# A change to a kernel

A Trainium2 kernel in raw Bass. Each change is traced through the code before it is run; then its result is given, and at the end why.

## The inputs

The reference program's inputs, by name, type and shape:

~~~text
x: float32 [2, 2048, 512]
cond_1024: float32 [2, 512]
L0_cond_Wx: float32 [512, 512]
L0_cond_Wh: float32 [512, 512]
L0_cond_b: float32 [512]
L0_ffn_w1: float32 [2048, 512]
L0_ffn_b1: float32 [2048]
L0_ffn_w2: float32 [512, 2048]
L0_ffn_b2: float32 [512]
~~~

## The kernel

This version passes the check below. Parts that the changes do not touch are left out, as marked.

~~~python
from contextlib import ExitStack
import concourse.bass as bass
from concourse import mybir
ALU = mybir.AluOpType
ACT = mybir.ActivationFunctionType
F32 = mybir.dt.float32
BF16 = mybir.dt.bfloat16
F16 = mybir.dt.float16
U16 = mybir.dt.uint16
I16 = mybir.dt.int16
I32 = mybir.dt.int32
AX_X = mybir.AxisListType.X
AX_XY = mybir.AxisListType.XY
P = 128
BATCH, T, D, F = 2, 2048, 512, 2048
KT = D // P
FT = F // P
COLS = P
CHUNKS = COLS // BATCH
STEPS = T // CHUNKS
SEAM = COLS - BATCH
GUESS = 20
FIXED = 12
# ... lines 24 to 26 left out
WH_SCALE = 256.0
SEAM_TOL = 2.0 ** -17
GTOK = 512
NTOK = BATCH * T
GROUPS = NTOK // GTOK
SLOTS_PER_GROUP = GTOK // COLS
FIRST_GROUP = (STEPS - GUESS) // SLOTS_PER_GROUP
assert FIRST_GROUP * SLOTS_PER_GROUP == STEPS - GUESS == FIXED
X_ORDER = tuple((i + FIRST_GROUP) % GROUPS for i in range(GROUPS))
HALF = GTOK // 2
# ... lines 37 to 40 left out
def guess_of(n):
    step = STEPS - GUESS + (n - GUESS_FROM) // 2
# ... lines 43 to 56 stand in the diff
PAIRS = FT // 2
LAST_TURN = GROUPS - 1
UNCHECKED = 2
ACC_RING = 4
LATE = HELD[0]
SCALED_PAIRS = (GROUPS - 1) * PAIRS + LATE // 2
EPS = 1e-8
ROUND = 1.5 * 2.0 ** 23
ACT_MAX = 255.0
# ... lines 66 to 75 stand in the diff
IDLE_BANK = 7
SPARE_BANK, HIDDEN_BANK = 4, 5
STAT_LINKS = 6
def rnn_ffn_program(nc, xT, h0T, wx, wh, bT, w1, b1T, w2, b2T, ident, yT):
    with ExitStack() as ctx:
        def sb(name, shape, dt):
            return ctx.enter_context(nc.sbuf_tensor(name, shape, dt))
# ... lines 83 to 89 stand in the diff
            return area if dtype == F32 else area.bitcast(dtype)
        xw_words = STEPS * KT * COLS
        xw_area = part(0, xw_words)
        xw = xw_area.rearrange("p (s k c) -> p s k c", s=STEPS, k=KT)
        q_words = GROUPS * KT * GTOK // 2
# ... lines 95 to 111 left out
        idle_in = part(after_fixed + 3584, GTOK // 2, BF16)
        seam_diff = part(after_fixed + 3584, 512).rearrange("p (k c) -> p k c", k=KT)
        keep_words = FT * GTOK
        keep_at = xw_words + D - keep_words
        assert keep_at + KEPT * keep_words == work + keep_words
# ... lines 117 to 134 stand in the diff
        w2t = sb("w2t", [P, FT, D], F16)
        w1_ints = w2t
        x_done = x_in[:, X_ORDER[2]:X_ORDER[2] + 2]
# ... lines 138 to 143 stand in the diff
            return last_keep[:, last_at(f):last_at(f) + 2, :]
        spill = nc.dram_tensor("spill", (SPILL, P, keep_words), F32, kind="Internal").ap()
# ... lines 146 to 149 left out
        b2_sb = sb("b2_sb", [P, KT], F32)
# ... lines 151 to 154 left out
        w2_scale = sb("w2_scale", [P, KT], F32)
        w2_inv = sb("w2_inv", [P, KT], F32)
# ... lines 157 to 167 left out
        s_hid = sb("s_hid", [P, 1], F32)
        s_hid_inv = sb("s_hid_inv", [P, 1], F32)
        s1 = sb("s1", [P, FT], F32)
        s1_inv = sb("s1_inv", [P, FT], F32)
        s1_bits = sb("s1_bits", [P, FT], F32)
        late_max = sb("late_max", [P, FT - LATE], F32)
        hid_parts = sb("hid_parts", [P, SCALED_PAIRS + FT - LATE], F32)
        bq1 = sb("bq1", [P, FT], F32)
        t1 = sb("t1", [P, FT], F32)
        scale1 = sb("scale1", [P, FT], F32)
        bias1 = sb("bias1", [P, FT], F32)
        s2 = sb("s2", [P, KT], F32)
        s2_inv = sb("s2_inv", [P, KT], F32)
        s2_bits = sb("s2_bits", [P, KT], F32)
        bq2 = sb("bq2", [P, KT], F32)
        t2 = sb("t2", [P, KT], F32)
        bank = ctx.enter_context(nc.psum_tensor("bank", [P, 8, 512], F32))
# ... lines 185 to 199 left out
        w2_turned = sem("w2_turned")
# ... lines 201 to 240 left out
        acc_ready = sem("acc_ready")
        half_ready = sem("half_ready")
        acc_seen = sem("acc_seen")
        acc_kept = sem("acc_kept")
        spare_kept = sem("spare_kept")
        kept_seen = sem("kept_seen")
        spilled = [sem(f"spilled{n}") for n in range(QUARTERS)]
        fetched = [sem(f"fetched{n}") for n in range(QUARTERS)]
        hid_ready = sem("hid_ready")
        hid_turned = sem("hid_turned")
        hid_row = sem("hid_row")
# ... lines 252 to 271 stand in the diff
        def load_flag(engine):
            return engine.value_load(redo_flag[:, :], min_val=0, max_val=P)
        def while_seams_differ(engine, flag, repair, then=lambda: None):
            with engine.If(flag != 0):
                with engine.Fori(1, CHUNKS) as r:
# ... lines 277 to 293 left out
        def xw_part(i, r, t):
            first = X_ORDER[i] * SLOTS_PER_GROUP + t * (SLOTS_PER_GROUP // 2)
# ... lines 296 to 298 left out
        def _(sp):
# ... lines 300 to 335 left out
            for i in range(KT):
                nc.sync.dma_start_transpose(w2t[:, :, i * P:(i + 1) * P],
                                            w2_ints[:, i, :]).then_inc(w2_turned, 16)
            piece = keep_words // QUARTERS
            per = PAIRS // QUARTERS
            for s, g in enumerate(SPILLED):
                for n in range(QUARTERS):
                    sp.wait_ge(acc_kept, ACC_RING + s * PAIRS + (n + 1) * per)
                    if s > 0:
                        sp.wait_ge(spilled[n], 16 * s)
                    at = STORED_AT[g] * keep_words + n * piece
# ... lines 347 to 354 stand in the diff
                        sp.wait_ge(fetched[n], 16 * s)
# ... lines 356 to 381 stand in the diff
            nc.gpsimd.dma_start(b1_sb[:, :], b1T).then_inc(b12_in, 16)
            nc.gpsimd.dma_start(b2_sb[:, :], b2T).then_inc(b12_in, 16)
            nc.gpsimd.memset(ones[:, :], 1.0).then_inc(ones_set, 1)
            nc.gpsimd.memset(ones_col[:, :], 1.0).then_inc(ones_set, 1)
            def x_sums(i):
# ... lines 387 to 394 left out
                nc.gpsimd.tensor_tensor(x_sum(i, 1), x_part(i, 0, 1), x_part(i, 0, 0),
                                        ALU.subtract).then_inc(x_sums_ready, 1)
                pool.wait_ge(x_sums_ready, done + 1)
                nc.gpsimd.tensor_tensor(x_sum(i, 3), x_part(i, 1, 1), x_part(i, 0, 1),
                                        ALU.subtract).then_inc(x_sums_ready, 1)
                nc.gpsimd.tensor_tensor(x_sum(i, 2), x_part(i, 1, 1), x_sum(i, 1),
                                        ALU.subtract).then_inc(x_sums_ready, 1)
                pool.wait_ge(x_sums_ready, done + 3)
                nc.gpsimd.tensor_tensor(x_sum(i, 4), x_part(i, 1, 0), x_sum(i, 2),
# ... lines 404 to 422 stand in the diff
            pe.wait_ge(idle_set, 1)
            idle_products(IDLE_START, 7, idle_in[:, 0:P], idle_in)
            def half_product(n, at, weights, x_half, first=False):
                for k in range(2):
                    for j in range(2):
                        mm = nc.tensor.matmul(bank[:, at, j * HALF:(j + 1) * HALF],
                                              weights[:, k, j * P:(j + 1) * P], x_half[:, k, :],
                                              start=(first and j == 0 and k == 0), stop=(k == 1),
                                              skip_group_check=True)
# ... lines 432 to 587 left out
            for t in range(1, FIXED + 1):
                fix_step(t)
            pe.wait_ge(w2_turned, 16 * KT)
            def keep_going(n, at=IDLE_BANK):
                idle_products(n, at, w1t[:, 0, 0:P], w1t[:, 0, 0:GTOK])
            pe.wait_ge(fixed_ready, 2 * (FIXED - 1))
            keep_going(IDLE_STATES[0])
            spread_stat(0, lambda: keep_going(IDLE_STATES[1]))
            keep_going(IDLE_STATES[2])
            count_seams(0, 3)
            def first_pair(states_in, pair, made, by_k=False, last=False):
                tiles = [(f, k) for f in (2 * pair, 2 * pair + 1) for k in range(KT)]
                if by_k:
                    tiles.sort(key=lambda t: t[1])
                for f, k in tiles:
                    if by_k and f == 0:
                        pe.wait_ge(q_ready, k + 1)
                    mm = nc.tensor.matmul(bank[:, f % 8, :], w1t[:, k, f * P:(f + 1) * P],
# ... lines 606 to 642 left out
            pe.wait_ge(acc_kept, all_kept - 1)
            pe.wait_ge(hid_ready, 1)
            nc.tensor.transpose(bank[0:1, HIDDEN_BANK, 0:P], s_hid[:, :], id32[:, :]).then_inc(
# ... lines 646 to 648 left out
            nc.tensor.matmul(bank[:, HIDDEN_BANK, P:P + 1], ones[:, :], stat_row[:, 0:1], start=True,
                             stop=True).then_inc(hid_spread, 1)
# ... lines 651 to 696 stand in the diff
            for k in range(KT):
                nc.scalar.dma_start(x_in[:, X_ORDER[0], k, :], x0_v[k]).then_inc(x0_in[k], 16)
            act.wait_ge(small_in, 32)
            def keep_direct(j):
                act.wait_ge(xw_acc, j + 1)
                first = X_ORDER[0] * SLOTS_PER_GROUP
                nc.scalar.activation(xw[:, first:first + SLOTS_PER_GROUP, j, :],
                                     bank[:, j, :].rearrange("p (s c) -> p s c", c=COLS),
                                     ACT.Identity, bias=b_sb[:, j:j + 1]).then_inc(xw_kept, 1)
# ... lines 706 to 862 left out
            for turn, g in enumerate(TURNS[:-1]):
# ... lines 864 to 869 left out
                for pair in range(PAIRS):
# ... lines 871 to 873 left out
                    if staged and pair % (PAIRS // QUARTERS) == 0:
                        act.wait_ge(spilled[pair * QUARTERS // PAIRS], (staged[-1] + 1) * 16)
                    f = 2 * pair
                    keep_pair(keep[:, at, f:f + 2, :], f)
            for pair in range(PAIRS):
                f = 2 * pair
                if f not in HELD:
                    act.wait_ge(acc_ready, (GROUPS - 1) * PAIRS + pair + 1)
                    if f > HELD[-1]:
                        act.wait_ge(acc_seen, pair - HELD[0] // 2 + 1)
# ... lines 884 to 922 stand in the diff
                ins.then_inc(link, 1)
                dve.wait_ge(link, value)
            nc.vector.memset(idle_in, 0.0).then_inc(idle_set, 1)
            dve.sem_inc(w_in_free, 2)
            W_LINKS = 6
            def begin_integers(g, scales, inverses, absmax, first, n):
                par = g % 2
                dve.wait_ge(w_landed[par], g * 8 + (16 - 8 * par))
                src = w_in[:, par, :].rearrange("p (a d) -> p a d", a=n)
                cols = slice(first, first + n)
# ... lines 933 to 938 left out
                for a in range(n):
                    last = nc.vector.tensor_scalar(src[:, a, :], src[:, a, :],
# ... lines 941 to 1167 left out
            def chain(ins):
                count[0] += 1
                linked(ins, sc_link, count[0])
            def bias_steps(b, s_inv, t):
                chain(nc.vector.tensor_tensor(t[:, :], b[:, :], s_inv[:, :], ALU.mult))
                chain(nc.vector.tensor_scalar(t[:, :], t[:, :], ROUND, None, ALU.add))
                chain(nc.vector.tensor_scalar(t[:, :], t[:, :], ROUND, None, ALU.subtract))
            def quantised_bias(bq, b, s, t):
                chain(nc.vector.tensor_tensor(t[:, :], t[:, :], s[:, :], ALU.mult))
                chain(nc.vector.tensor_tensor(t[:, :], t[:, :], b[:, :], ALU.subtract))
                chain(nc.vector.tensor_tensor(bq[:, :], b[:, :], t[:, :], ALU.add))
            def early_scales():
# ... lines 1180 to 1185 left out
                dve.sem_inc(sums_scale_ready, 1)
            early_scales()
            def quantise(turn):
                states_of = group_states(TURNS[turn])
                for k in range(KT):
                    out = q_ints[:, Q_SLOT[TURNS[turn]], k, :].rearrange("p (s c) -> p s c", c=COLS)
                    last = nc.vector.tensor_scalar(out, states_of[:, k], s_in_inv[:, :], 0.0,
                                                   ALU.mult, ALU.max)
                last.then_inc(q_ready, 1)
# ... lines 1195 to 1203 stand in the diff
                    source = last_pair(f) if g == LAST else keep[:, STORED_AT[g], f:f + 2, :]
                    nc.vector.tensor_reduce(hid_parts[:, columns:columns + 1], source, AX_XY,
                                            ALU.max).then_inc(kept_seen, 1)
                    columns += 1
            for f, width in ((LATE, 2), (LATE + 2, 2), (LATE + 4, 2), (LATE + 6, 1), (LATE + 7, 1)):
                if f == FT - 2:
                    dve.wait_ge(half_ready, 1)
                else:
                    dve.wait_ge(acc_ready, (GROUPS - 1) * PAIRS + f // 2 + 1)
                last = nc.vector.tensor_reduce(late_max[:, f - LATE:f - LATE + width],
# ... lines 1214 to 1217 left out
            dve.wait_ge(acc_seen, PAIRS - HELD[0] // 2)
# ... lines 1219 to 1222 left out
            nc.vector.tensor_reduce(s_hid[:, :], hid_parts[:, :], AX_X, ALU.max).then_inc(hid_ready, 1)
            dve.wait_ge(hid_turned, 1)
            nc.vector.tensor_reduce(stat_row[:, 0:1], bank[0:1, HIDDEN_BANK, 0:P], AX_X,
                                    ALU.max).then_inc(hid_row, 1)
            dve.wait_ge(hid_spread, 1)
# ... lines 1228 to 1293 stand in the diff
    from concourse.bass_utils import run_bass_kernel_spmd
# ... lines 1295 to 1297 left out
    def by_partition(a, tiles):
# ... lines 1299 to 1320 left out
~~~

## The check

Each version is built for the chip and then run in the instruction-level simulator with its race detector on. The run must end, and the outputs must be finite and agree with the reference within bounds. A version can fail by a data race, a semaphore race, a deadlock, NaN or inf, wrong values, a read of memory that it has not written, or a refusal by the build. The simulator fills memory that was never written with NaN and refuses most reads of bytes that still belong to an earlier tile. The race detector takes semaphore waits and drains, with what follows from them, as order. Queue order serves between TensorE's matmuls and transposes, except in the row-tile case below; on another engine it does not order a compute instruction's write after an earlier compute instruction's read, whatever the distance. It also counts as data races, when nothing orders them, two engines on one PSUM bank and 32-partition quadrant, reads included; two matmuls from different row tiles of one tiling mode into one bank and quadrant; and two Pool instructions in which different Q7 cores both read or both write the same 16 partitions, the cores being counted from each operand's start partition. A wait on an engine's compute instruction covers its earlier compute instructions. Most reads of SBUF or PSUM bytes last written under another tensor's name are refused, padding included.

## Change 1, to the kernel above

~~~diff
--- before.py
+++ after.py
@@ -43,14 +43,15 @@
     return step if n >= GUESS_FROM and (n - GUESS_FROM) % 2 == 0 and step < STEPS else None
 KEPT, SPILL = 4, 3
 LAST = 4
-HELD = (8, 9, 10, 11)
-PLACE = {0: 0, 1: 1, 2: 2, 3: 3, 5: 0, 6: 1, 7: 2}
+HELD = (8, 9)
+PLACE = {0: 0, 1: 1, 2: 2, 3: 3, 5: 1, 6: 2, 7: 3}
 SPILLED = (5, 6, 7)
 TURNS = (5, 6, 7, 3, 0, 1, 2, LAST)
 def tokens(g):
     return (g + FIRST_GROUP) % GROUPS
 STORED_AT = {5: 0, 6: 3, 7: 0, 3: 3, 0: 0, 1: 1, 2: 2}
-Q_SLOT = (0, 1, 2, 3, 6, 5, 4, 7)
+Q_SLOT = (0, 1, 2, 3, 7, 5, 4, 6)
+FREE_SLOTS = (Q_SLOT[TURNS[0]], Q_SLOT[TURNS[1]])
 AHEAD = 2
 assert GROUPS == KEPT + SPILL + 1
 QUARTERS = 4
@@ -66,10 +67,13 @@
 W_MIN, W_MAX = -128.0, 127.0
 LOWEST = -1.0e30
 BITS_UNIT = 2.0 ** -24
-HQ_RING = 8
-OWN = (0, 4, 8, 12)
-Y_RING = KT
-TOGETHER = 3
+ORDER = (LAST, 0, 1, 2, 3, 5, 6, 7)
+SIGN_BIT = 32768.0
+Y_SUM, Y_CROSS = 6, 7
+QUARTER = FT // 2 * HALF // 2
+RING_WORDS = 2560
+def y_chain(o):
+    return 4 + o % 2
 IDLE_START = 7
 IDLE_STATES = (5, 2, 1)
 IDLE_HIDDEN = (4, 1, 3)
@@ -83,7 +87,7 @@
         def sem(name):
             return ctx.enter_context(nc.semaphore(name))
         arena_words = (STEPS * KT * COLS + (1 + STEPS) * D + FT * GTOK
-                       + HQ_RING * GTOK // 2 + GTOK)
+                       + RING_WORDS)
         arena = sb("arena", [P, arena_words], F32)
         def part(at, words, dtype=F32):
             area = arena[:, at:at + words]
@@ -117,18 +121,15 @@
         keep_flat = part(keep_at, KEPT * keep_words)
         keep = keep_flat.rearrange("p (g f t) -> p g f t", g=KEPT, f=FT)
         rings = work + keep_words
-        hidden = part(rings, HQ_RING * GTOK // 2, U16).rearrange("p (r t) -> p r t", r=HQ_RING)
-        hq = part(rings, HQ_RING * GTOK // 2, F16).rearrange("p (r t) -> p r t", r=HQ_RING)
         q_first_ints = part(rings, KT * GTOK // 2, U16).rearrange("p (k t) -> p k t", k=KT)
         q_first = part(rings, KT * GTOK // 2, F16).rearrange("p (k t) -> p k t", k=KT)
-        u_own = part(rings + HQ_RING * GTOK // 2, GTOK, I16).rearrange(
-            "p (r t) -> p r t", r=2)
         last_tiles = FT - len(HELD)
         last_keep = part(0, last_tiles * GTOK).rearrange("p (f t) -> p f t", f=last_tiles)
-        xb = part(last_tiles * GTOK, KT * GTOK).rearrange("p (k t) -> p k t", k=KT)
-        y_scaled = part((last_tiles + KT) * GTOK, GTOK)
-        assert (last_tiles + KT + 1) * GTOK <= keep_at
         assert Q_SLOT[LAST] * KT * GTOK // 2 >= last_tiles * GTOK
+        xb_at = 6144
+        xb = part(xb_at, KT * GTOK).rearrange("p (k t) -> p k t", k=KT)
+        spare_at = xb_at + KT * GTOK
+        assert spare_at + 512 <= keep_at
         w1_words = sb("w1_words", [P, KT * F // 2], F32)
         w1t = w1_words[:, :].bitcast(F16).rearrange("p (k f) -> p k f", k=KT)
         wx_sums = w1_words[:, 0:4 * 2 * HALF].rearrange("p (i k n) -> p i k n", i=4, k=2)
@@ -138,6 +139,46 @@
         assert X_ORDER[3] == X_ORDER[2] + 1
         w2_ints = x_done.bitcast(F16).rearrange("p g k t -> p (g k t)").rearrange(
             "p (i f) -> p i f", i=KT)
+        w2_sum1 = part(rings, QUARTER, F16).rearrange("p (k n) -> p k n", k=8)
+        w2_sum2 = part(rings + QUARTER, QUARTER, F16).rearrange("p (k n) -> p k n", k=8)
+        w2_sum4 = [part(at, QUARTER // 2, F16).rearrange("p (k n) -> p k n", k=4)
+                   for at in (rings + 2 * QUARTER, spare_at)]
+        signs = part(FREE_SLOTS[0] * KT * GTOK // 2, QUARTER, U16).rearrange("p (k n) -> p k n", k=8)
+        negated = part(FREE_SLOTS[1] * KT * GTOK // 2, QUARTER, F16).rearrange("p (k n) -> p k n", k=8)
+        def w2_part(c, r):
+            return w2t[:, 8 * c:8 * c + 8, r * HALF:(r + 1) * HALF]
+        def w2_weights(n, k, j):
+            cols = slice(j * P, (j + 1) * P)
+            if n == 3:
+                return w2_sum4[k // 4][:, k % 4, cols]
+            return {1: w2_part(0, 0), 2: w2_part(1, 0), 4: w2_part(1, 1), 5: w2_sum1, 6: w2_sum2,
+                    7: w2_part(0, 1)}[n][:, k, cols]
+        def own_slot(n, words):
+            return w1_words[:, n * QUARTER:n * QUARTER + words]
+        def quarter_area(o, c, t):
+            if o % 2 == 0:
+                slot = {(0, 0): 0, (0, 1): 1, (1, 0): 2, (1, 1): 3} if o == 0 else {
+                    (0, 0): 1, (0, 1): 3, (1, 0): 0, (1, 1): 2}
+                return own_slot(slot[c, t], QUARTER)
+            return part({(0, 0): 3072, (1, 0): 4096, (0, 1): 5120, (1, 1): keep_at + 3072}[c, t],
+                        QUARTER)
+        def quarter(o, c, t, dtype=U16):
+            return quarter_area(o, c, t).bitcast(dtype).rearrange("p (f t) -> p f t", t=HALF)
+        def quarter_sum(o, n):
+            if n == 3:
+                return quarter(o, 0, 1, F16)
+            at = (0 if o % 2 == 0 else keep_at) + (1, 2, 4).index(n) * QUARTER
+            return part(at, QUARTER, F16).rearrange("p (f t) -> p f t", t=HALF)
+        def y_sums(o, r):
+            if o == 0:
+                area = own_slot((0, 2)[r], QUARTER)
+            else:
+                area = part(keep_at + 4096 + (2 * r + 1 - o % 2) * QUARTER, QUARTER)
+            return area.rearrange("p (d t) -> p d t", d=2)
+        def y_part(o, r, t):
+            return y_sums(o, r)[:, :, t * HALF:(t + 1) * HALF]
+        def half_tokens(t):
+            return slice(t * HALF, (t + 1) * HALF)
         def last_at(f):
             return f if f < HELD[0] else f - len(HELD)
         def last_pair(f):
@@ -252,20 +293,32 @@
         hid_spread = sem("hid_spread")
         sums_scale_ready = sem("sums_scale_ready")
         scales1_ready = sem("scales1_ready")
+        w2_summed = sem("w2_summed")
+        w2_masked = sem("w2_masked")
+        w2_encoded = sem("w2_encoded")
+        held_scales = sem("held_scales")
+        s2_link = sem("s2_link")
         scales2_ready = sem("scales2_ready")
-        relu_ready = sem("relu_ready")
-        own_rounded = sem("own_rounded")
-        own_ready = sem("own_ready")
-        hq_used = sem("hq_used")
-        y_acc = sem("y_acc")
-        y_half = sem("y_half")
-        y_ready = sem("y_ready")
-        xb_landed = [sem(f"xb_landed{k}") for k in range(KT)]
-        xb_begun = sem("xb_begun")
-        xb_ready = sem("xb_ready")
-        y_stored = [sem(f"y_stored{k}") for k in range(KT)]
+        b00_half = sem("b00_half")
+        b10_part = sem("b10_part")
+        b_made = {ct: sem(f"b{ct[0]}{ct[1]}_made") for ct in ((0, 0), (0, 1), (1, 0), (1, 1))}
+        t_made = {n: sem(f"t{n}_made") for n in range(1, 5)}
+        y_product = {n: sem(f"y_product{n}") for n in range(1, 8)}
+        y_kept_p1 = sem("y_kept_p1")
+        y_kept_p16 = sem("y_kept_p16")
+        y_kept_p167 = sem("y_kept_p167")
+        y_added_00 = sem("y_added_00")
+        y_added_01 = sem("y_added_01")
+        y_added_11 = sem("y_added_11")
+        y_made_10 = sem("y_made_10")
+        x_back = [sem(f"x_back{r}") for r in range(2)]
+        y_whole = [sem(f"y_whole{r}") for r in range(2)]
+        x_added = sem("x_added")
+        y_stored = [sem(f"y_stored{r}") for r in range(2)]
+        last_stored = sem("last_stored")
         xT_v = xT.rearrange("(k p) (g t) -> g p k t", p=P, t=GTOK)
-        yT_v = yT.rearrange("(k p) (g t) -> g k p t", p=P, t=GTOK)
+        xTr_v = xT.rearrange("(r d p) (g t) -> g r p d t", r=2, p=P, t=GTOK)
+        yTr_v = yT.rearrange("(r d p) (g t) -> g r p d t", r=2, p=P, t=GTOK)
         xTk_v = xT.rearrange("(k p) (g t) -> g k p t", p=P, t=GTOK)
         w1_v = w1.rearrange("(i a p) d -> i p a d", a=4, p=P)
         w2_v = w2.rearrange("(i p) f -> i p f", p=P)
@@ -347,8 +400,8 @@
                     nc.sync.dma_start(spill[s, :, n * piece:(n + 1) * piece],
                                       keep_flat[:, at:at + piece]).then_inc(spilled[n], 16)
             def fetch(s, quarters):
-                sp.wait_ge(relu_ready, (s + 1) * (PAIRS - len(OWN)))
-                sp.wait_ge(own_ready, (s + 1) * len(OWN))
+                for made in b_made.values():
+                    sp.wait_ge(made, s + 3)
                 for n in quarters:
                     sp.wait_ge(spilled[n], 16 * SPILL)
                     if s > 0:
@@ -356,26 +409,44 @@
                     at = PLACE[SPILLED[s]] * keep_words + n * piece
                     nc.sync.dma_start(keep_flat[:, at:at + piece],
                                       spill[s, :, n * piece:(n + 1) * piece]).then_inc(fetched[n], 16)
-            def store(g):
-                for d in range(KT):
-                    sp.wait_ge(y_ready, Y_RING + g * KT + d + 1)
-                    nc.sync.dma_start(yT_v[tokens(g), d], xb[:, d]).then_inc(y_stored[d], 16)
-            def load_again(g):
-                for d in range(KT):
-                    sp.wait_ge(y_stored[d], g * 16)
-                    nc.sync.dma_start(xb[:, d], xTk_v[tokens(g), d]).then_inc(xb_landed[d], 16)
+            def load_again(o, r):
+                if o == 1:
+                    sp.wait_ge(y_stored[r], 16)
+                nc.sync.dma_start(xb[:, 2 * r:2 * r + 2], xTr_v[tokens(ORDER[o]), r]).then_inc(
+                    x_back[r], 16)
+            def store(o, r):
+                sp.wait_ge(y_whole[r], o + 1)
+                source = xb[:, 2 * r:2 * r + 2] if o == 0 else y_sums(o, r)
+                nc.sync.dma_start(yTr_v[tokens(ORDER[o]), r], source).then_inc(y_stored[r], 16)
+            FETCHES = {(0, 0): ((0, (0, 1)),), (1, 1): ((0, (2,)),), (1, 0): ((0, (3,)), (1, (0,))),
+                       (2, 1): ((1, (1,)),), (2, 0): ((1, (2, 3)),), (3, 1): ((2, (0,)),),
+                       (3, 0): ((2, (1,)),), (4, 1): ((2, (2,)),), (4, 0): ((2, (3,)),)}
             sp.wait_ge(acc_ready, GROUPS * PAIRS)
-            for d in range(KT):
-                nc.sync.dma_start(xb[:, d], xTk_v[tokens(0), d]).then_inc(xb_landed[d], 16)
-            for g in range(2 * SPILL):
-                store(g)
-                load_again(g + 1)
-                fetch(g // 2, (0, 1) if g % 2 == 0 else (2, 3))
-            store(GROUPS - 2)
-            load_again(GROUPS - 1)
-            store(GROUPS - 1)
-            for d in range(KT):
-                sp.wait_ge(y_stored[d], 16 * GROUPS)
+            load_again(0, 1)
+            for ct in ((1, 0), (1, 1)):
+                sp.wait_ge(b_made[ct], 1)
+            load_again(0, 0)
+            for o in range(GROUPS - 1):
+                for r in (1, 0):
+                    store(o, r)
+                    load_again(o + 1, r)
+                    for s, quarters in FETCHES.get((o, r), ()):
+                        fetch(s, quarters)
+            o = GROUPS - 1
+            def store_quarter(r, t, source):
+                nc.sync.dma_start(yTr_v[tokens(ORDER[o]), r][:, :, half_tokens(t)], source).then_inc(
+                    last_stored, 16)
+            sp.wait_ge(y_added_11, o + 1)
+            store_quarter(1, 1, y_part(o, 1, 1))
+            sp.wait_ge(y_added_00, o + 1)
+            store_quarter(0, 0, y_part(o, 0, 0))
+            sp.wait_ge(y_made_10, o + 1)
+            store_quarter(1, 0, xb[:, 2:4, half_tokens(0)])
+            sp.wait_ge(y_added_01, o + 1)
+            store_quarter(0, 1, y_part(o, 0, 1))
+            for r in range(2):
+                sp.wait_ge(y_stored[r], 16 * (GROUPS - 1))
+            sp.wait_ge(last_stored, 64)
         @block.gpsimd
         def _(pool):
             nc.gpsimd.dma_start(states[:, 0, :, 0:BATCH], h0T).then_inc(h0_in, 16)
@@ -404,19 +475,67 @@
                                         ALU.subtract).then_inc(x_sums_ready, 1)
             for i in range(1, GROUPS):
                 x_sums(i)
-            pool.wait_ge(scales2_ready, 1)
-            with pool.Fori(0, GROUPS) as g:
-                for d in range(KT):
-                    pool.wait_ge(xb_landed[d], g * 16 + 16)
-                    pool.sem_inc(xb_begun, 1)
-                    nc.gpsimd.tensor_scalar(xb[:, d], xb[:, d], bq2[:, d:d + 1], None,
-                                            ALU.add).then_inc(xb_ready, 1)
+            pool.wait_ge(w2_turned, 16 * KT)
+            pool.wait_ge(acc_ready, PAIRS)
+            nc.gpsimd.tensor_tensor(w2_sum1, w2_part(0, 1), w2_part(1, 1),
+                                    ALU.add).then_inc(w2_summed, 1)
+            pool.wait_ge(w2_summed, 1)
+            nc.gpsimd.tensor_tensor(w2_sum2, w2_sum1, w2_part(0, 0),
+                                    ALU.subtract).then_inc(w2_summed, 1)
+            nc.gpsimd.tensor_tensor(w2_part(0, 1), w2_part(0, 0), w2_part(0, 1),
+                                    ALU.subtract).then_inc(w2_summed, 1)
+            pool.wait_ge(w2_summed, 2)
+            for n in range(2):
+                rows = slice(4 * n, 4 * n + 4)
+                nc.gpsimd.tensor_tensor(w2_sum4[n], w2_part(1, 0)[:, rows], w2_sum2[:, rows],
+                                        ALU.subtract).then_inc(w2_summed, 1)
+            count = [0]
+            def chain(ins):
+                count[0] += 1
+                ins.then_inc(s2_link, 1)
+                pool.wait_ge(s2_link, count[0])
+            pool.wait_ge(scales1_ready, 1)
+            held = slice(HELD[0], HELD[-1] + 1)
+            nc.gpsimd.tensor_scalar(scale1[:, held], s1_bits[:, held], s_hid_inv[:, :], None, ALU.mult)
+            nc.gpsimd.tensor_scalar(bias1[:, held], bq1[:, held], s_hid_inv[:, :], None,
+                                    ALU.mult).then_inc(held_scales, 1)
+            chain(nc.gpsimd.tensor_scalar(s2[:, :], w2_scale[:, :], s_hid[:, :], None, ALU.mult))
+            nc.gpsimd.tensor_scalar(s2_bits[:, :], s2[:, :], 1.0 / BITS_UNIT, None, ALU.mult)
+            chain(nc.gpsimd.tensor_scalar(s2_inv[:, :], w2_inv[:, :], s_hid_inv[:, :], None, ALU.mult))
+            chain(nc.gpsimd.tensor_tensor(t2[:, :], b2_sb[:, :], s2_inv[:, :], ALU.mult))
+            chain(nc.gpsimd.tensor_scalar(t2[:, :], t2[:, :], ROUND, None, ALU.add))
+            chain(nc.gpsimd.tensor_scalar(t2[:, :], t2[:, :], ROUND, None, ALU.subtract))
+            chain(nc.gpsimd.tensor_tensor(t2[:, :], t2[:, :], s2[:, :], ALU.mult))
+            chain(nc.gpsimd.tensor_tensor(t2[:, :], t2[:, :], b2_sb[:, :], ALU.subtract))
+            nc.gpsimd.tensor_tensor(bq2[:, :], b2_sb[:, :], t2[:, :],
+                                    ALU.add).then_inc(scales2_ready, 1)
+            for o in range(GROUPS - 1):
+                for r in (1, 0):
+                    pool.wait_ge(x_back[r], 16 * (o + 1))
+                    if r == 1:
+                        pool.wait_ge(y_added_11, o + 1)
+                        pool.wait_ge(y_made_10, o + 1)
+                    else:
+                        pool.wait_ge(y_added_00, o + 1)
+                        pool.wait_ge(y_added_01, o + 1)
+                    x_of = xb[:, 2 * r:2 * r + 2]
+                    nc.gpsimd.tensor_tensor(x_of if o == 0 else y_sums(o, r), y_sums(o, r), x_of,
+                                            ALU.add).then_inc(y_whole[r], 1)
+            o = GROUPS - 1
+            pool.wait_ge(x_back[0], 16 * GROUPS)
+            pool.wait_ge(x_back[1], 16 * GROUPS)
+            for d in (2, 3):
+                x_of = xb[:, d, half_tokens(0)]
+                last = nc.gpsimd.tensor_scalar(x_of, x_of, bq2[:, d:d + 1], None, ALU.add)
+            last.then_inc(x_added, 1)
+            for kept, r, t in ((y_kept_p1, 0, 0), (y_kept_p16, 0, 1), (y_kept_p167, 1, 1)):
+                pool.wait_ge(kept, 2 * o + 2)
+                nc.gpsimd.tensor_tensor(y_part(o, r, t), y_part(o, r, t),
+                                        xb[:, 2 * r:2 * r + 2, half_tokens(t)],
+                                        ALU.add).then_inc(x_added, 1)
         @block.tensor
         def _(pe):
             pe.sem_inc(acc_kept, ACC_RING)
-            pe.sem_inc(hq_used, HQ_RING)
-            pe.sem_inc(y_ready, Y_RING)
-            pe.sem_inc(y_half, 1)
             def idle_products(n, at, weights, source):
                 for _ in range(n):
                     nc.tensor.matmul(bank[:, at, :], weights, source, start=True, stop=True)
@@ -651,46 +770,88 @@
             keep_going(IDLE_HIDDEN[2], SPARE_BANK)
             pe.wait_ge(acc_kept, all_kept)
             pe.wait_ge(scales1_ready, 1)
-            def second_product(g, f, d):
-                return nc.tensor.matmul(bank[:, 4 + d, :], w2t[:, f, d * P:(d + 1) * P],
-                                        hq[:, f % HQ_RING, :], start=(f == 0), stop=(f == FT - 1))
-            def wait_hidden(g, f):
-                first = f - f % 2
-                mine = sum(o < first for o in OWN)
-                if first in OWN:
-                    pe.wait_ge(own_ready, g * len(OWN) + mine + 1)
-                else:
-                    pe.wait_ge(relu_ready, g * (PAIRS - len(OWN)) + first // 2 - mine + 1)
-            def opening_products(g):
-                for f in range(2):
-                    wait_hidden(g, f)
-                    for d in range(KT - 1):
-                        if f == 0:
-                            pe.wait_ge(y_ready, g * KT + d + 1)
-                        second_product(g, f, d)
-                pe.wait_ge(y_half, g + 1)
-                for f in range(2):
-                    second_product(g, f, KT - 1).then_inc(hq_used, 1)
-            def last_products(g):
-                for d in range(KT):
-                    for f in range(FT - TOGETHER, FT):
-                        if d == 0:
-                            wait_hidden(g, f)
-                        mm = second_product(g, f, d)
-                        if d == KT - 1:
-                            mm.then_inc(hq_used, 1)
-                    if d < KT - 1:
-                        mm.then_inc(y_acc, 1)
-            def second_products(g):
-                opening_products(g)
-                for f in range(2, FT - TOGETHER):
-                    wait_hidden(g, f)
-                    for d in range(KT):
-                        mm = second_product(g, f, d)
-                    mm.then_inc(hq_used, 1)
-                last_products(g)
-            with pe.Fori(0, GROUPS) as g:
-                second_products(g)
+            pe.wait_ge(w2_encoded, 4)
+            pe.wait_ge(w2_summed, 5)
+            def y_half_product(n, at, source, first=False, rows=range(8), wait_at={}):
+                for i, k in enumerate(rows):
+                    if k in wait_at:
+                        pe.wait_ge(wait_at[k], 1)
+                    for j in range(2):
+                        mm = nc.tensor.matmul(bank[:, at, j * HALF:(j + 1) * HALF], w2_weights(n, k, j),
+                                              source[:, k, :], start=(first and i == 0 and j == 0),
+                                              stop=(i == 7), skip_group_check=True)
+                mm.then_inc(y_product[n], 1)
+            def y1(o):
+                if o == 0:
+                    pe.wait_ge(b00_half, 1)
+                    y_half_product(1, y_chain(o), quarter(o, 0, 0, F16), first=True,
+                                   wait_at={4: b_made[0, 0]})
+                    return
+                pe.wait_ge(b_made[0, 0], o + 1)
+                if o >= 2:
+                    pe.wait_ge(y_made_10, o - 1)
+                y_half_product(1, y_chain(o), quarter(o, 0, 0, F16), first=True)
+            def y2(o):
+                if o == 0:
+                    pe.wait_ge(b10_part, 1)
+                    y_half_product(2, Y_SUM, quarter(o, 1, 0, F16), first=True,
+                                   rows=(2, 3, 4, 5, 6, 7, 0, 1), wait_at={0: b_made[1, 0]})
+                    return
+                pe.wait_ge(b_made[1, 0], o + 1)
+                pe.wait_ge(y_added_00, o)
+                y_half_product(2, Y_SUM, quarter(o, 1, 0, F16), first=True)
+            def y6(o):
+                pe.wait_ge(t_made[2], o + 1)
+                pe.wait_ge(y_kept_p1, 2 * o + 2)
+                y_half_product(6, y_chain(o), quarter_sum(o, 2))
+            def y7(o):
+                pe.wait_ge(t_made[3], o + 1)
+                pe.wait_ge(y_kept_p16, 2 * o + 2)
+                y_half_product(7, y_chain(o), quarter_sum(o, 3))
+            def y5(o):
+                pe.wait_ge(t_made[1], o + 1)
+                if o >= 1:
+                    pe.wait_ge(y_added_01, o)
+                y_half_product(5, Y_CROSS, quarter_sum(o, 1), first=True)
+            def y4(o):
+                pe.wait_ge(t_made[4], o + 1)
+                pe.wait_ge(y_kept_p167, 2 * o + 2)
+                y_half_product(4, y_chain(o), quarter_sum(o, 4))
+            def y3(o):
+                pe.wait_ge(b_made[1, 1], o + 1)
+                pe.wait_ge(y_added_11, o + 1)
+                y_half_product(3, Y_CROSS, quarter(o, 1, 1, F16))
+            y1(0)
+            y2(0)
+            y5(0)
+            y6(0)
+            y1(1)
+            y7(0)
+            y2(1)
+            y4(0)
+            y3(0)
+            for o in range(1, GROUPS - 2):
+                y6(o)
+                y1(o + 1)
+                y7(o)
+                y5(o)
+                y4(o)
+                y2(o + 1)
+                y3(o)
+            o = GROUPS - 2
+            y6(o)
+            y1(o + 1)
+            y7(o)
+            y5(o)
+            y4(o)
+            y3(o)
+            o = GROUPS - 1
+            y6(o)
+            y5(o)
+            y7(o)
+            y2(o)
+            y4(o)
+            y3(o)
         @block.scalar
         def _(act):
             x0_v = xTk_v[X_ORDER[0]]
@@ -884,39 +1045,90 @@
                     keep_pair(last_keep[:, last_at(f):last_at(f) + 2, :], f,
                               first_kept=spare_kept if f % 8 == SPARE_BANK and f > HELD[-1] else None)
             act.wait_ge(scales1_ready, 1)
-            def relus(g, source, fetches=None, first=False):
-                for f in range(0, FT, 2):
-                    if f == 4 and not first:
-                        scale_output(g - 1)
-                    if f in OWN:
-                        continue
-                    if fetches is not None:
-                        act.wait_ge(fetched[f * QUARTERS // FT], fetches * 16)
-                    act.wait_ge(hq_used, g * FT + f + 2)
-                    if source is None and f in HELD:
-                        for e in range(2):
-                            made = nc.scalar.activation(
-                                hidden[:, (f + e) % HQ_RING, :], bank[:, (f + e) % 8, :], ACT.Relu,
-                                bias=bias1[:, f + e:f + e + 1], scale=scale1[:, f + e:f + e + 1])
-                    else:
-                        src = last_pair(f) if source is None else source(f)
-                        made = nc.scalar.activation(hidden[:, f % HQ_RING:f % HQ_RING + 2, :], src,
-                                                    ACT.Relu, scale=s_hid_inv[:, 0:1])
-                    made.then_inc(relu_ready, 1)
-            def scale_output(g):
-                d = KT - 1
-                act.wait_ge(hq_used, HQ_RING + g * FT + FT)
-                act.wait_ge(y_ready, Y_RING + g * KT)
-                nc.scalar.mul(y_scaled[:, :], bank[:, 4 + d, :],
-                              s2_bits[:, d:d + 1]).then_inc(y_half, 1)
-            relus(0, lambda f: keep[:, 0, f:f + 2, :], first=True)
+            def relu_quarter(o, c, t):
+                if ORDER[o] in SPILLED:
+                    for n in (2 * c, 2 * c + 1):
+                        act.wait_ge(fetched[n], 16 * (SPILLED.index(ORDER[o]) + 1))
+                nc.scalar.activation(quarter(o, c, t),
+                                     keep[:, PLACE[ORDER[o]], 8 * c:8 * c + 8, half_tokens(t)], ACT.Relu,
+                                     scale=s_hid_inv[:, 0:1]).then_inc(b_made[c, t], 1)
+            def first_uppers():
+                def kept_tiles(t):
+                    at = last_at(HELD[-1] + 1)
+                    return nc.scalar.activation(quarter(0, 1, t)[:, len(HELD):],
+                                                last_keep[:, at:last_tiles, half_tokens(t)], ACT.Relu,
+                                                scale=s_hid_inv[:, 0:1])
+                kept_tiles(0).then_inc(b10_part, 1)
+                act.wait_ge(held_scales, 1)
+                both = w1_words[:, 2 * QUARTER:4 * QUARTER].bitcast(U16).rearrange(
+                    "p (a f t) -> p f a t", a=2, t=HALF)
+                for f in HELD:
+                    held = nc.scalar.activation(both[:, f - FT // 2],
+                                                bank[:, f % 8, :].rearrange("p (a t) -> p a t", a=2),
+                                                ACT.Relu, bias=bias1[:, f:f + 1],
+                                                scale=scale1[:, f:f + 1])
+                held.then_inc(b_made[1, 0], 1)
+                kept_tiles(1).then_inc(b_made[1, 1], 1)
+            def keep_sums(o, r, t, kept):
+                out = y_part(o, r, t)
+                for j in range(2):
+                    d = 2 * r + j
+                    nc.scalar.activation(out[:, j], bank[:, y_chain(o), j * HALF:(j + 1) * HALF],
+                                         ACT.Identity, bias=bq2[:, d:d + 1],
+                                         scale=s2_bits[:, d:d + 1]).then_inc(kept, 1)
+            def sums_free(o, r):
+                if o >= 3:
+                    act.wait_ge(y_stored[r], 16 * (o - 1))
+            def y_keep_p1(o):
+                act.wait_ge(y_product[1], o + 1)
+                if o == 0:
+                    act.wait_ge(t_made[1], 1)
+                sums_free(o, 0)
+                keep_sums(o, 0, 0, y_kept_p1)
+            def y_keep_p16(o):
+                act.wait_ge(y_product[6], o + 1)
+                keep_sums(o, 0, 1, y_kept_p16)
+            def y_keep_p167(o):
+                act.wait_ge(y_product[7], o + 1)
+                if o == 0:
+                    act.wait_ge(t_made[4], 1)
+                sums_free(o, 1)
+                keep_sums(o, 1, 1, y_kept_p167)
+            def lowers(o):
+                if o >= 2:
+                    act.wait_ge(y_product[7], o - 1)
+                relu_quarter(o, 0, 0)
+                if o == 2:
+                    act.wait_ge(y_product[3], 1)
+                relu_quarter(o, 0, 1)
+            def upper(o, t):
+                if o >= 2:
+                    act.wait_ge(y_product[3], o - 1)
+                if o == 2:
+                    act.wait_ge(y_whole[t], 1)
+                relu_quarter(o, 1, t)
+            first_uppers()
             act.wait_ge(scales2_ready, 1)
-            with act.Fori(1, LAST) as g:
-                relus(g, lambda f: keep[:, g, f:f + 2, :])
-            relus(LAST, None)
-            with act.Fori(SPILLED[0], GROUPS) as g:
-                relus(g, lambda f: keep[:, g - SPILLED[0], f:f + 2, :],
-                      fetches=g - (SPILLED[0] - 1))
+            y_keep_p1(0)
+            act.wait_ge(b_made[0, 1], 1)
+            relu_quarter(1, 0, 0)
+            y_keep_p16(0)
+            upper(1, 0)
+            relu_quarter(1, 0, 1)
+            y_keep_p167(0)
+            upper(1, 1)
+            y_keep_p1(1)
+            lowers(2)
+            for o in range(1, GROUPS):
+                y_keep_p16(o)
+                if o + 1 < GROUPS:
+                    upper(o + 1, 1)
+                y_keep_p167(o)
+                if o + 1 < GROUPS:
+                    upper(o + 1, 0)
+                    y_keep_p1(o + 1)
+                if o + 2 < GROUPS:
+                    lowers(o + 2)
         @block.vector
         def _(dve):
             def linked(ins, link, value):
@@ -1195,9 +1407,25 @@
             for turn in range(1, AHEAD):
                 quantise(turn)
             columns = 0
+            def to_bits(n):
+                weights = (w2_sum1, w2_sum2, w2_part(0, 1), w2_part(1, 1))[n]
+                if n > 0:
+                    dve.wait_ge(w2_encoded, n)
+                nc.vector.tensor_scalar(signs, weights, 0.0, SIGN_BIT, ALU.is_lt, ALU.mult)
+                nc.vector.tensor_scalar(negated, weights, -1.0, None,
+                                        ALU.mult).then_inc(w2_masked, 1)
+                dve.wait_ge(w2_masked, 2 * n + 1)
+                nc.vector.tensor_tensor(weights, weights, negated, ALU.max).then_inc(w2_masked, 1)
+                dve.wait_ge(w2_masked, 2 * n + 2)
+                nc.vector.tensor_tensor(weights.bitcast(U16), weights, signs,
+                                        ALU.add).then_inc(w2_encoded, 1)
             for turn, g in enumerate(TURNS):
                 if turn + AHEAD < GROUPS:
                     quantise(turn + AHEAD)
+                if 3 <= turn < 7:
+                    if turn == 3:
+                        dve.wait_ge(w2_summed, 5)
+                    to_bits(turn - 3)
                 for pair in range(LATE // 2 if g == LAST else PAIRS):
                     f = 2 * pair
                     dve.wait_ge(acc_kept, ACC_RING + turn * PAIRS + pair + 1)
@@ -1228,66 +1456,97 @@
             chain(nc.vector.tensor_scalar(s_hid[:, :], bank[:, HIDDEN_BANK, P:P + 1], EPS,
                                           1.0 / ACT_MAX, ALU.max, ALU.mult))
             linked(nc.vector.reciprocal(s_hid_inv[:, :], s_hid[:, :]), scales1_ready, 1)
-            def output(g, tiles, last=False):
-                for d in tiles:
-                    dve.wait_ge(xb_ready, g * KT + d + 1)
-                    if d == KT - 1 and not last:
-                        dve.wait_ge(y_half, 1 + g + 1)
-                        nc.vector.tensor_tensor(xb[:, d], y_scaled[:, :], xb[:, d],
-                                                ALU.add).then_inc(y_ready, 1)
-                        continue
-                    if d < KT - 1:
-                        dve.wait_ge(y_acc, g * (KT - 1) + d + 1)
-                    else:
-                        dve.wait_ge(hq_used, HQ_RING + g * FT + FT)
-                    nc.vector.scalar_tensor_tensor(
-                        out=xb[:, d], in0=bank[:, 4 + d, :], scalar=s2_bits[:, d:d + 1],
-                        in1=xb[:, d], op0=ALU.mult, op1=ALU.add).then_inc(y_ready, 1)
-            def hidden_pair(g, f, source):
-                dve.wait_ge(hq_used, g * FT + f + 2)
-                nc.vector.tensor_scalar(hidden[:, f % HQ_RING:f % HQ_RING + 2, :], source,
-                                        s_hid_inv[:, :], 0.0, ALU.mult,
-                                        ALU.max).then_inc(own_ready, 1)
-            def held_pair(g, f):
-                for e in range(2):
-                    nc.vector.tensor_scalar(u_own[:, e, :], bank[:, (f + e) % 8, :],
-                                            scale1[:, f + e:f + e + 1], bias1[:, f + e:f + e + 1],
-                                            ALU.mult, ALU.add).then_inc(own_rounded, 1)
-                dve.wait_ge(own_rounded, 2)
-                dve.wait_ge(hq_used, g * FT + f + 2)
-                nc.vector.tensor_scalar(hidden[:, f % HQ_RING:f % HQ_RING + 2, :], u_own[:, :, :], 0.0,
-                                        ACT_MAX, ALU.max, ALU.min).then_inc(own_ready, 1)
-            def hidden_group(g, source, fetches=None):
-                for f in OWN:
-                    if f == 4:
-                        output(g - 1, range(KT - 1))
-                    if f == 8:
-                        output(g - 1, range(KT - 1, KT))
-                    if fetches is not None:
-                        dve.wait_ge(fetched[f * QUARTERS // FT], fetches * 16)
-                    if source is None and f in HELD:
-                        held_pair(g, f)
-                    else:
-                        hidden_pair(g, f, last_pair(f) if source is None else source(f))
-            for f in OWN[:2]:
-                hidden_pair(0, f, keep[:, 0, f:f + 2, :])
-            chain(nc.vector.tensor_scalar(s2[:, :], w2_scale[:, :], s_hid[:, :], None, ALU.mult))
-            chain(nc.vector.reciprocal(s2_inv[:, :], s2[:, :]))
-            chain(nc.vector.tensor_scalar(s2_bits[:, :], s2[:, :], 1.0 / BITS_UNIT, None, ALU.mult))
-            bias_steps(b2_sb, s2_inv, t2)
-            quantised_bias(bq2, b2_sb, s2, t2)
-            chain(nc.vector.tensor_scalar(scale1[:, :], s1_bits[:, :], s_hid_inv[:, :], None, ALU.mult))
-            chain(nc.vector.tensor_scalar(bias1[:, :], bq1[:, :], s_hid_inv[:, :], None, ALU.mult))
-            dve.sem_inc(scales2_ready, 1)
-            for f in OWN[2:]:
-                hidden_pair(0, f, keep[:, 0, f:f + 2, :])
-            with dve.Fori(1, LAST) as g:
-                hidden_group(g, lambda f: keep[:, g, f:f + 2, :])
-            hidden_group(LAST, None)
-            with dve.Fori(SPILLED[0], GROUPS) as g:
-                hidden_group(g, lambda f: keep[:, g - SPILLED[0], f:f + 2, :],
-                             fetches=g - (SPILLED[0] - 1))
-            output(GROUPS - 1, range(KT), last=True)
+            def quarter_of_last(t, tiles):
+                return nc.vector.tensor_scalar(quarter(0, 0, t)[:, tiles],
+                                               last_keep[:, tiles, half_tokens(t)], s_hid_inv[:, :],
+                                               0.0, ALU.mult, ALU.max)
+            quarter_of_last(0, slice(0, 4)).then_inc(b00_half, 1)
+            quarter_of_last(0, slice(4, 8)).then_inc(b_made[0, 0], 1)
+            quarter_of_last(1, slice(0, 8)).then_inc(b_made[0, 1], 1)
+            def sum1(o):
+                dve.wait_ge(b00_half, 1)
+                dve.wait_ge(b_made[0, 0], o + 1)
+                dve.wait_ge(b_made[0, 1], o + 1)
+                nc.vector.tensor_tensor(quarter_sum(o, 1), quarter(o, 0, 1), quarter(o, 0, 0),
+                                        ALU.subtract).then_inc(t_made[1], 1)
+            def sum2(o):
+                dve.wait_ge(b_made[1, 1], o + 1)
+                dve.wait_ge(t_made[1], o + 1)
+                nc.vector.tensor_tensor(quarter_sum(o, 2), quarter(o, 1, 1), quarter_sum(o, 1),
+                                        ALU.subtract).then_inc(t_made[2], 1)
+            def sum3(o):
+                dve.wait_ge(b_made[1, 1], o + 1)
+                dve.wait_ge(t_made[1], o + 1)
+                nc.vector.tensor_tensor(quarter_sum(o, 3), quarter(o, 1, 1), quarter(o, 0, 1),
+                                        ALU.subtract).then_inc(t_made[3], 1)
+            def sum4(o):
+                dve.wait_ge(b_made[1, 0], o + 1)
+                dve.wait_ge(t_made[2], o + 1)
+                nc.vector.tensor_tensor(quarter_sum(o, 4), quarter(o, 1, 0), quarter_sum(o, 2),
+                                        ALU.subtract).then_inc(t_made[4], 1)
+            def scaled_onto(o, at, r, out):
+                for j in range(2):
+                    d = 2 * r + j
+                    last = nc.vector.scalar_tensor_tensor(
+                        out=out[:, j], in0=bank[:, at, j * HALF:(j + 1) * HALF],
+                        scalar=s2_bits[:, d:d + 1], in1=out[:, j], op0=ALU.mult, op1=ALU.add)
+                return last
+            def y_add_00(o):
+                dve.wait_ge(y_product[2], o + 1)
+                dve.wait_ge(y_kept_p1, 2 * o + 2)
+                if o == GROUPS - 1:
+                    dve.wait_ge(x_added, 2)
+                scaled_onto(o, Y_SUM, 0, y_part(o, 0, 0)).then_inc(y_added_00, 1)
+            def y_add_11(o):
+                dve.wait_ge(y_product[5], o + 1)
+                dve.wait_ge(y_kept_p167, 2 * o + 2)
+                if o == GROUPS - 1:
+                    dve.wait_ge(x_added, 4)
+                scaled_onto(o, Y_CROSS, 1, y_part(o, 1, 1)).then_inc(y_added_11, 1)
+            def y_add_01(o):
+                dve.wait_ge(y_product[3], o + 1)
+                dve.wait_ge(y_kept_p16, 2 * o + 2)
+                if o == GROUPS - 1:
+                    dve.wait_ge(x_added, 3)
+                scaled_onto(o, Y_CROSS, 0, y_part(o, 0, 1)).then_inc(y_added_01, 1)
+            def y_make_10(o):
+                dve.wait_ge(y_product[4], o + 1)
+                if o == GROUPS - 1:
+                    dve.wait_ge(x_added, 1)
+                    last = scaled_onto(o, y_chain(o), 1, xb[:, 2:4, half_tokens(0)])
+                else:
+                    out = y_part(o, 1, 0)
+                    for j in range(2):
+                        last = nc.vector.tensor_scalar(
+                            out[:, j], bank[:, y_chain(o), j * HALF:(j + 1) * HALF],
+                            s2_bits[:, 2 + j:3 + j], bq2[:, 2 + j:3 + j], ALU.mult, ALU.add)
+                last.then_inc(y_made_10, 1)
+            sum1(0)
+            sum2(0)
+            y_add_00(0)
+            sum3(0)
+            sum4(0)
+            sum1(1)
+            y_add_11(0)
+            sum2(1)
+            y_make_10(0)
+            sum3(1)
+            for o in range(1, GROUPS - 1):
+                y_add_01(o - 1)
+                y_add_00(o)
+                sum4(o)
+                sum1(o + 1)
+                y_add_11(o)
+                sum2(o + 1)
+                y_make_10(o)
+                sum3(o + 1)
+            o = GROUPS - 1
+            y_add_01(o - 1)
+            sum4(o)
+            y_add_11(o)
+            y_add_00(o)
+            y_make_10(o)
+            y_add_01(o)
 def kernel(**inputs):
     import numpy as np
     import concourse.bacc as bacc
~~~

### Trace

1. The diff, hunk by hunk.
- Constants: `HELD` becomes (8, 9), `PLACE` moves groups 5, 6, 7 to keep slots 1, 2, 3, `Q_SLOT` swaps the slots of groups 4 and 7, and `FREE_SLOTS` is new.
- `ORDER`, `Y_SUM`, `Y_CROSS`, `QUARTER`, `RING_WORDS` and `y_chain` replace the ring constants.
- Arena: the `hidden`, `hq` and `u_own` rings go, and `xb` stays at word 6144.
- New views: `w2_sum1/2/4`, `signs`, `negated`, `own_slot` over `w1_words`, `quarter`, `quarter_sum` and `y_sums`.
- Semaphores: one per product, sum and quarter.
- SP: loads by halves, stores by halves or quarters, fetches by quarters.
- Pool: sums of w2, the second scales, the addition of x.
- PE: seven half products per group.
- ACT: quarter ReLUs and kept sums.
- DVE: `to_bits`, `quarter_of_last`, sums and additions.

2. Arena arithmetic. `xw_words` = 32·4·128 = 16384 and `keep_words` = 8192, so `keep_at` = 8704. The assert gives `work` = 33280, so `rings` = 41472. The arena is 16384 + 16896 + 8192 + 2560 = 44032 words. `QUARTER` = 16/2·256/2 = 1024. The sums of w2 take `rings` +0, +1024 and +2048 (512 words), ending at 44032. The second half of `w2_sum4` is 8192..8704. Nothing leaves the arena, and its size is unchanged, since the old rings were 8·256 + 512 = 2560.

3. Does `last_keep` meet the inputs still being multiplied? `last_tiles` = 14, so it covers 0..7168. The last group's integers sit in slot 7, 7168..8192. Tiles 14 and 15 go to 6144..7168, slot 6, which belongs to group 7 at turn 2. The assert 7168 >= 7168 holds.

4. Do `signs` (slot 5, 5120..6144) and `negated` (slot 4, 4096..5120) meet anything live? Slot 4 held group 6, turn 1, and slot 5 held no group, since the integers of group 5, turn 0, are in `q_first`, while `to_bits` runs in turns 3..6. ACT overwrites 4096..5120 with f = 10 in the last turn, after `act.wait_ge(acc_seen, pair - HELD[0] // 2 + 1)`, here 2. The late reductions are DVE instructions behind every `to_bits`, so a wait on them would cover those reads. The increment itself is in left-out lines.

5. The `to_bits` chain: `signs` and `negated` are written, `w2_masked` becomes 2n+1, the max raises it to 2n+2, and the add raises `w2_encoded`. The next trip begins with `dve.wait_ge(w2_encoded, n)`. For n = 0, 1, 3 the reads and rewrites are separated by waits. PE takes `w2_encoded` 4 and `w2_summed` 5, against 1+1+1+2 = 5 increments. These counts agree.

6. Does `xb` overwrite live data? The half r = 1 is 7168..8192, loaded after `acc_ready` 64, when the last group's products have ended. The half r = 0 is 6144..7168, tiles 14 and 15 of `last_keep`. SP waits for `b_made` of (1,0) and (1,1), which come after `kept_tiles(0)` and `kept_tiles(1)`. This closes.

7. Next, the first writers into `w1_words`, which previously held only the first weights at this stage. `quarter(0, 0, 0)` gives slot 0, so `own_slot(0, 1024)` is `w1_words[:, 0:1024]`. The first writer is `quarter_of_last(0, slice(0, 4)).then_inc(b00_half, 1)` on DVE: four tiles of 256 2-byte values, 1024 values, words 0..512. The question is whether every PE read of `w1t` is finished by then.

8. The DVE path to that write: `dve.wait_ge(hid_spread, 1)`, left-out lines 1228 onward being in the diff as context, then the chained `tensor_scalar` on `s_hid`, then `reciprocal` with `scales1_ready`, then `quarter_of_last`. The last signal from PE on this path is `hid_spread`, raised by the matmul of `ones[:, :]` into `HIDDEN_BANK`. That wait covers that matmul and the PE work before it, including the first products.

9. What PE issues after that matmul: the line right behind it is `keep_going(IDLE_HIDDEN[2], SPARE_BANK)`. Its body is `idle_products(n, at, w1t[:, 0, 0:P], w1t[:, 0, 0:GTOK])` with n = 3. The moving operand is k = 0, F16 columns 0..512, which is `w1_words` words 0..256. The stationary operand is words 0..64. Both lie inside words 0..512, which DVE writes.

10. Could another wait place the three idle matmuls before the DVE write? PE afterwards waits for `acc_kept`, `scales1_ready`, `w2_encoded` and `w2_summed`. These hold PE's later work back and tell DVE nothing. The idle matmuls carry no increment. The next PE increment is `y_product[1]`, and DVE's earliest wait for a product is in `y_add_00(0)`, well after `quarter_of_last`. `scales1_ready` is raised by DVE itself. The Trainium skill's overview says that the engines run in parallel and synchronise only through semaphores. No edge exists from these reads to the write.

11. Was this harmless before? The old first hidden pair went to `hidden` in `rings` at 41472 and beyond, and nothing wrote `w1_words` in this phase. The new view makes the idle operands live storage. The idle results are discarded in bank 4, where `y1(0)` starts with `first=True`, so values need not suffer; the access pair is still unordered.

12. The remaining places, briefly. ACT's first uppers write slots 2 and 3, words 2048..4096, clear of the idle operands. Banks: held tiles 8 and 9 are in banks 0 and 1, chains in 4 and 5, `Y_SUM` in 6 and `Y_CROSS` in 7. `y1(o)` for o >= 2 waits for `y_made_10` of o-2, the reader of the same chain bank. `y2` waits for `y_added_00`. At the end `x_added` is 1 for the bias half, then 2, 3, 4 in the order DVE expects. No cycle shows in the first trips: PE's `y5(0)`, ACT's `y_keep_p1(0)` and DVE's `sum1(0)` are each fed by earlier work.

13. Weighing: the unordered pair of steps 7 to 10 exists on every schedule, because it comes from straight-line code without a wait, and it occurs before the second products begin. Nothing printed points to an earlier build refusal. The forecast is that the race detector reports the DVE write into `w1_words` against PE's idle reads of `w1t`.

Verdict before the run: it fails with a data race (chance of passing: 6 in 100).

### Result

The version failed with a data race.

~~~text
RaceCondition: Single-core race (core 0)
WRITE(w1_words) without proper synchronization with prior op READ(w1_words) which is PE instruction #1764, but this WRITE is only synchronized with PE instructions through #1761.
Prior Instruction I-2178 :  PE Matmult out=[dt.float32@bank_set+2048:[[4096, 128], [1, 512]]] in=[dt.float16@w1_words_set:[[8192, 128], [1, 512]], dt.float16@w1_words_set:[[8192, 128], [1, 128]]] start_tensor_calc=True stop_tensor_calc=True tile_size=(128, 128) tile_position=(0, 0) 
Current Instruction I-5759 : DVE TensorScalarPtr wait:S[scales1_ready]>=1 out=[dt.uint16@w1_words_set:[[8192, 128], [1, 1024]]] in=[dt.float32@arena_set:[[44032, 128], [512, 4], [1, 256]], dt.float32@s_hid_inv_set:[[1, 128], [1, 1]], 0] op0=AluOpType.mult reverse0=False op1=AluOpType.max reverse1=False apply_transpose=False is_tensor_scalar_addr=False is_scalar_tensor_tensor=False is_tensor_tensor_scan=False negate_second_output=False  update:S[b00_half]++1
~~~

## Trying a fix

Steps 7 to 10 found it. PE #1764 is the last of the three idle matmuls; DVE knows PE through #1761, the `hid_spread` matmul. A repair must supply a PE signal after those reads. Raised behind `acc_kept` `all_kept`, it can also order ACT's last kept tiles, likely unordered before `kept_tiles(0)`; `relu_quarter(1, 0, 1)` also lacks order before `upper(1, 1)`.

~~~diff
--- before.py
+++ after.py
@@ -768,6 +768,8 @@
             nc.tensor.matmul(bank[:, HIDDEN_BANK, P:P + 1], ones[:, :], stat_row[:, 0:1], start=True,
                              stop=True).then_inc(hid_spread, 1)
-            keep_going(IDLE_HIDDEN[2], SPARE_BANK)
+            keep_going(IDLE_HIDDEN[2] - 1, SPARE_BANK)
             pe.wait_ge(acc_kept, all_kept)
+            nc.tensor.matmul(bank[:, SPARE_BANK, :], w1t[:, 0, 0:P], w1t[:, 0, 0:GTOK], start=True,
+                             stop=True).then_inc(hid_spread, 1)
             pe.wait_ge(scales1_ready, 1)
             pe.wait_ge(w2_encoded, 4)
@@ -1108,4 +1110,5 @@
                     act.wait_ge(y_whole[t], 1)
                 relu_quarter(o, 1, t)
+            act.wait_ge(hid_spread, 2)
             first_uppers()
             act.wait_ge(scales2_ready, 1)
@@ -1117,4 +1120,5 @@
             relu_quarter(1, 0, 1)
             y_keep_p167(0)
+            act.wait_ge(b_made[0, 1], 2)
             upper(1, 1)
             y_keep_p1(1)
@@ -1461,4 +1465,5 @@
                                                last_keep[:, tiles, half_tokens(t)], s_hid_inv[:, :],
                                                0.0, ALU.mult, ALU.max)
+            dve.wait_ge(hid_spread, 2)
             quarter_of_last(0, slice(0, 4)).then_inc(b00_half, 1)
             quarter_of_last(0, slice(4, 8)).then_inc(b_made[0, 0], 1)
~~~

The third idle matmul now raises `hid_spread` to 2, and DVE waits for it before writing `w1_words`. The signal needs only ACT's finished keeps, so no cycle arises; its increment follows the one counted by the wait for 1. The added `b_made[0, 1]` wait counts one DVE and one ACT increment, both earlier. The main risk is another hidden race among the many new areas or in left-out lines. Chance of passing: 66 in 100.

The patched version passed the check.

The run confirms that the patched version passes; it was not run on a chip. The patch cures the reported pair, but the shared signal also holds DVE behind ACT's last kept tile, giving up that overlap. An earlier signal on the last idle matmul would serve DVE. "A repair must supply a PE signal after those reads" is too strict: idle matmuls that read other storage would also remove the pair. That #1761 is the `hid_spread` matmul follows from the printed code, which issues it right before the three idle matmuls, #1762 to #1764. That ACT's kept tiles lacked order rests on left-out lines. "The signal needs only ACT's finished keeps" is false: PE also waits for `hid_ready` before it. Neither ACT wait was tested alone.

## Why change 1 failed

The rule that decides comes from the check: between engines, semaphore waits and drains, with what follows from them, make the order. In the passing kernel the same idle products stood, but the second phase wrote `hidden` in `rings`, not `w1_words`.

On a chip this race would do no harm by the code and the PSUM page: the idle sums go to bank 4, nothing reads them, and `y1(0)` opens there with `first=True`, clearing the bank's bits so both halves are overwritten. Not run.

The trace in hindsight. The forecast was right, and by the true cause. Steps 8 to 10 decided it, and they hold. Step 4 rested partly on left-out lines, as it said. Step 12 was brief about ACT's own hazards: `upper(1, 1)` overwrites tiles 6 and 7 of group 0 in `keep`, which `relu_quarter(1, 0, 1)` reads, and in the failing version ACT does not wait for `b_made[0, 1]` to reach 2 before that write. The patched version adds that wait. The message does not name that pair, and no run shows it failing by itself.

To carry over. When a change turns a finished weight buffer into scratch, list every remaining reader of it, filler matmuls with discarded results included. For each other engine that reads it, check that the new writer waits, directly or through other waits, for the completion of the last reader, of a later compute instruction on that engine, or of a drain behind it.
